# A change to a kernel

A Trainium2 kernel in Tile for eight cores. Each change is traced through the code before it is run; then its result is given, and at the end why.

## The inputs

From the reference program:

~~~python
kernel_name = 'mk_early_fusion_d1_tok_img768_r4_0e612b'
~~~

The reference program's inputs, by name, type and shape, before any split over the cores:

~~~text
x: bfloat16 [32, 3, 224, 224]
txt: bfloat16 [32, 77, 192]
L0_tok_W: bfloat16 [192, 3, 16, 16]
L0_tok_b: bfloat16 [192]
L0_attn_dw_w: bfloat16 [192, 1, 9]
L0_attn_pw_w: bfloat16 [12, 16, 16]
L0_attn_pw_b: bfloat16 [192]
L0_attn_ak_w: bfloat16 [12, 9, 16]
L0_attn_ak_b: bfloat16 [108]
L0_attn_pt_w: bfloat16 [192, 192]
L0_attn_pt_b: bfloat16 [192]
L0_ffn_Wg: bfloat16 [192, 8]
L0_ffn_W1: bfloat16 [8, 192, 1024]
L0_ffn_W2: bfloat16 [8, 512, 192]
~~~

## The kernel

This version passes the check below. Parts that the changes do not touch are left out, as marked.

~~~python
import numpy as np
import ml_dtypes
import concourse.bass as bass
import concourse.tile as tile
from concourse import mybir
from concourse.libnrt import PhysicalAddress
from concourse.replica_groups import get_dma_mask_from_physical
from concourse.libnrt import logical_to_physical_core_id
BF = mybir.dt.bfloat16
F32 = mybir.dt.float32
U32 = mybir.dt.uint32
I32 = mybir.dt.int32
ALU = mybir.AluOpType
ACTF = mybir.ActivationFunctionType
AX = mybir.AxisListType
NB = 4
L = 333
D = 192
T = 111
NT = 3
H = 12
KK = 9
IPG = 16
E = 8
HF = 512
CAP = int(1.2 * 32 * L / E)
REG = 768
CH = 256
RW = 196
BIG = 1 << 20
W = 400
def input_shard_spec():
    c = ("core_a", "core_b", "hbm")
    return {"x": (c, None, None, None), "txt": (c, None, None)}
def _hilbert(p):
    n = 1 << p
    pts = np.zeros((n * n, 2), dtype=np.int32)
# ... lines 38 to 53 left out
def _consts():
# ... lines 55 to 69 left out
    ut = np.zeros((128, 256), np.float32)
# ... lines 71 to 90 left out
    io = np.tile(np.arange(8, dtype=np.float32), (128, 1))
    z = np.zeros((128, 3 * 384), np.float32)
    z[0:98] = c["pm"]
    a = np.concatenate([si, mk, io], axis=1)
    b2 = np.concatenate([z, ut, val], axis=1)
    return (np.ascontiguousarray(a).astype(ml_dtypes.bfloat16),
            np.ascontiguousarray(b2).astype(ml_dtypes.bfloat16))
class Plan:
    HOP = 0.15
    EPS = 0.15
    def __init__(self, slots):
        self.free = {}
        self.slots = {k: [0.0] * n for k, n in slots.items()}
        self.done = {}
    def start(self, it):
        op = it["next"]
        if op[0] == "wait":
            if any(k not in self.done for k in op[1]):
                return None
            return max([it["t"]] + [self.done[k] for k in op[1]])
        if op[0] == "acq":
            h = sorted(self.slots[op[1]])
            return None if len(h) < op[2] else max(it["t"], h[op[2] - 1])
        return max(it["t"] + self.HOP, self.free.get(op[0], 0.0))
    def step(self, it):
        t = self.start(it)
        op = it["next"]
        if op[0] == "acq":
            self.slots[op[1]] = sorted(self.slots[op[1]])[op[2]:]
        elif op[0] != "wait":
            t += op[1]
            self.free[op[0]] = t
        it["t"] = t
        self.pull(it)
    def pull(self, it):
        while True:
            op = it["next"] = next(it["g"], None)
            if op is not None and op[0] == "rel":
                self.slots[op[1]] += [it["t"]] * op[2]
            elif op is not None and op[0] == "done":
                self.done[op[1]] = it["t"] + (op[2] if len(op) > 2 else 0.0)
            else:
                return
    def run(self, gens):
        live = []
        for pr, g in gens:
            it = {"g": g, "t": 0.0, "pr": pr}
            self.pull(it)
            live.append(it)
        while True:
            live = [it for it in live if it["next"] is not None]
            if not live:
                return
            c = [(self.start(it), it["pr"], i) for i, it in enumerate(live)]
            c = [x for x in c if x[0] is not None]
            t0 = min(x[0] for x in c)
            i = min((x for x in c if x[0] <= t0 + self.EPS), key=lambda x: (x[1], x[0]))[2]
            self.step(live[i])
def kernel(tc: tile.TileContext, ins: dict, outs: list) -> None:
# ... lines 150 to 152 left out
    V, A, G, P, S = nc.vector, nc.scalar, nc.gpsimd, nc.tensor, nc.sync
# ... lines 154 to 166 left out
    er = np.tile(np.arange(8, dtype=np.float32) * REG, (128, 1))
    dr_er = nc.inline_tensor(er, name="cst_er")
    xd = [nc.dram_tensor(f"xd{q}", [E * REG, RW], BF) for q in range(2)]
    yd = [nc.dram_tensor(f"yd{q}", [2 * L * 2, 192], BF) for q in range(2)]
    import contextlib
    with contextlib.ExitStack() as es:
        cp = es.enter_context(tc.sbuf_pool(name="consts", bufs=1))
        wk = es.enter_context(tc.sbuf_pool(name="work", bufs=3))
        sk = es.enter_context(tc.sbuf_pool(name="small", bufs=4))
        pk = es.enter_context(tc.sbuf_pool(name="prod", bufs=4))
        fk = es.enter_context(tc.sbuf_pool(name="ffn", bufs=3))
        f4 = es.enter_context(tc.sbuf_pool(name="ffn4", bufs=4))
        xk = es.enter_context(tc.sbuf_pool(name="slots", bufs=6))
        pmm = es.enter_context(tc.psum_pool(name="pmm", bufs=4))
        ptp = es.enter_context(tc.psum_pool(name="ptp", bufs=2))
        pff = es.enter_context(tc.psum_pool(name="pff", bufs=2))
        def ct(name, shape, dt=BF):
            return cp.tile(shape, dt, name=name)
        big = ct("big", [128, 8 * NB * NT * 192])
        RV = big[:].rearrange("p (r f) -> p r f", r=8)
        X = [big[:, b * 3136:(b + 1) * 3136].rearrange("p (h w) -> p h w", h=14) for b in range(NB)]
        Wn = big[:, 12544:14080].rearrange("p (c f) -> p c f", c=2)
        Wp = big[:, 14080:15616].rearrange("p (c j o) -> p c j o", c=2, j=8)
        WT = big[0:96, 16128:18176].rearrange("p (j o) -> p j o", j=8)
        xin = ins["x"]
        csa = ct("csa", [128, 152 + 36 + 8])
        A.dma_start(csa[:], dr_a[:])
        si, mk, io8 = csa[:, 0:152], csa[:, 152:188], csa[:, 188:196]
        ident = si[:, 8:136]
        wv = ins["L0_tok_W"].rearrange("o c y x -> o (c y x)")
        A.dma_start(Wn[:, 0, :], wv[0:128, :])
        A.dma_start(Wn[:, 1, :], wv[64:192, :])
        def load_x(b, sh, eng):
            for c in range(3):
                eng.dma_start(X[b][48 * sh + c * 16:48 * sh + c * 16 + 16, :, 0:224 - 8 * sh],
                              xin[b, c].rearrange("(ph py) w -> py ph w", py=16)[:, :, 8 * sh:224])
        def shift_x(b):
            flat = big[:, b * 3136:(b + 1) * 3136]
            S.dma_start(flat[48:96, 0:3128], flat[0:48, 8:3136])
# ... lines 206 to 214 left out
        ut = csb[:, 1152:1408]
# ... lines 216 to 222 left out
        with nc.allow_non_contiguous_dma(reason="small"):
# ... lines 224 to 243 left out
        with nc.allow_non_contiguous_dma(reason="small"):
# ... lines 245 to 259 left out
        WG = ct("WG", [128, 2, 8])
# ... lines 261 to 266 left out
        for c in range(2):
            for h in range(2):
                tp = ptp.tile([128, 1024], BF, name="tp")
# ... lines 270 to 272 left out
        HB = [ct(f"HB{b}", [128, NT, 192]) for b in range(NB)]
        XT0 = [ct(f"XT0_{b}", [128, W]) for b in range(NB)]
        XT1 = [ct(f"XT1_{q}", [128, W]) for q in range(NB // 2)]
        XN = [ct(f"XN{b}", [128, 640]) for b in range(NB)]
        H2 = HB
        XK = [ct(f"XK{b}", [128, NT, 2, RW]) for b in range(NB)]
        for t_ in (*XT0, *XT1):
            V.memset(t_[:, 0:4], 0.0)
            V.memset(t_[:, 388:W], 0.0)
        for t_ in XN:
# ... lines 283 to 286 left out
        OSB = ct("OSB", [128, NB, NT, 192])
        mh = ct("mh", [128, NT], F32)
        V.memset(mh[:], -0.5)
        TT = NB * NT
        OH = ct("OH", [128, TT, 16])
        WW = ct("WW", [128, TT, 2], F32)
        PS = ct("PS", [128, TT, 16], F32)
        DS = ct("DS", [128, TT, 2], U32)
        W1 = ct("W1", [128, E, 2, 1024])
        G.memset(W1[0:64, :, 1, :], 0.0)
        W2 = ct("W2", [128, E, 4, 192])
        for e in range(E):
            S.dma_start(W1[:, e, 0, :], ins["L0_ffn_W1"][e, 0:128, :])
            S.dma_start(W1[64:128, e, 1, :], ins["L0_ffn_W1"][e, 128:192, :])
            S.dma_start(W2[:, e, :, :], ins["L0_ffn_W2"][e].rearrange("(j p) d -> p j d", p=128))
        xz = ct("xz", [128, 3, RW])
        G.memset(xz[:], 0.0)
        G.memset(xz[:, :, 192:194].bitcast(I32), BIG)
        for q in range(2):
            S.dma_start(xd[q][:, :].rearrange("(p i r) w -> p i (r w)", i=16, r=3),
                        xz[:].rearrange("p r w -> p (r w)").unsqueeze(1).to_broadcast([128, 16, 3 * RW]))
        def layernorm(src, out_, nm):
            yield "DVE", 1.2
            st = sk.tile([128, NT, 6], F32, name="st" + nm)
            mv = sk.tile([128, NT, 2], F32, name="mv" + nm)
            for t in range(NT):
                V.bn_stats(st[:, t, :], src[:, t, :])
                V.bn_aggr(mv[:, t, :], st[:, t, :])
            rs = sk.tile([128, NT], F32, name="rs" + nm)
            rv = sk.tile([128, NT], F32, name="rv" + nm)
            V.tensor_scalar(rv[:], mv[:, :, 1], 1e-5, None, ALU.add)
            yield "POOL", 0.85
            G.tensor_tensor(rs[:], rv[:], mh[:], ALU.pow)
            yield "DVE", 0.1
            nb = sk.tile([128, NT], F32, name="nb" + nm)
            V.scalar_tensor_tensor(nb[:], mv[:, :, 0], -1.0, rs[:], ALU.mult, ALU.mult)
            yield "ACT", 1.3
            for t in range(NT):
                A.activation(out_(t), src[:, t, :], ACTF.Identity, bias=nb[:, t:t + 1], scale=rs[:, t:t + 1])
        def three():
            x0 = pmm.tile([128, 2, 256], F32, name="mm")
            x1 = pmm.tile([128, 2, 256], F32, name="mm")
            r = [x0[:, 0, 0:192], x0[:, 1, 0:192], x1[:, 0, 0:192]]
            return tuple(r) + (x0[:, :, 0:192],)
        def evac3(dst, src):
            A.copy(dst[:, 0:2], src[3])
            A.copy(dst[:, 2], src[2])
        def front(b):
            yT = wk.tile([128, 2, 196], BF, name="yT")
            yield "wait", [f"x{b}"]
            yield "acq", "ff", 1
            yield "PE", 2.4
            yps = pff.tile([128, 512], F32, name="ff")
            xv = X[b][0:96].rearrange("p h (w j) -> p j h w", j=16)
            for c in range(2):
                for j in range(8):
                    P.matmul(yps[:, c * 196:(c + 1) * 196], lhsT=WT[:, j, c * 128:(c + 1) * 128], rhs=xv[:, j, :, :],
                             start=(j == 0), stop=(j == 7))
            yield "ACT", 0.6
            for c in range(2):
                A.activation(yT[:, c, :], yps[:, c * 196:(c + 1) * 196], ACTF.Identity, bias=tokbf[:, c:c + 1])
            yield "rel", "ff", 1
            yield "acq", "tp", 1
            yield "PE", 0.45
            tp = ptp.tile([128, 1024], BF, name="tp")
            tpv = tp[0:98, 0:384].rearrange("p (a d) -> p a d", a=2)
            for a in range(2):
                P.transpose(tpv[:, a, 0:128], yT[:, 0, a * 98:(a + 1) * 98], ident)
                P.transpose(tpv[:, a, 64:192], yT[:, 1, a * 98:(a + 1) * 98], ident)
            yb = wk.tile([98, 2, 192], BF, name="yb")
            yield "DVE", 0.3
            V.tensor_copy(yb[:], tpv)
            yield "rel", "tp", 1
            yield "acq", "mm", 2
            yield "PE", 1.4
            hps = three()
            for t in range(NT):
                srcs = [(pm[0:98, a, t * 128:t * 128 + 128], yb[:, a, :]) for a in range(2)]
                srcs.append((pm[0:77, 2, t * 128:t * 128 + 128], txt[:, b, :]))
                for i, (l_, r_) in enumerate(srcs):
                    P.matmul(hps[t], lhsT=l_, rhs=r_, start=(i == 0), stop=(i == len(srcs) - 1))
            yield "ACT", 0.6
            evac3(HB[b], hps)
            yield "rel", "mm", 2
            yield from layernorm(HB[b], lambda t: XN[b][:, t * 192:t * 192 + 192], "1")
            lo = 64 if b % 2 else 128
            qq = 64 * (b % 2)
            for src, dst, r0, r1 in ((0, XT0[b], 0, 128), (lo, XT1[b // 2], qq, qq + 64)):
                yield "acq", "tp", 1
                yield "PE", 0.2
                tp = ptp.tile([128, 1024], BF, name="tp")
                for t in range(NT):
                    P.transpose(tp[:, t * 128:t * 128 + 128], XN[b][:, t * 192 + src:t * 192 + src + 128], ident)
                yield "ACT", 0.38
                A.copy(dst[r0:r1, 4:388].rearrange("c (p t) -> c t p", t=NT),
                       tp[r0:r1, 0:384].rearrange("c (t p) -> c t p", t=NT))
                yield "rel", "tp", 1
            yield "done", f"front{b}"
        CW = ct("CW", [128, 9, 2, 128])
        AK = ct("AK", [128, 3, 108])
        AKB = ct("AKB", [128, 108])
        PTW = ct("PTW", [128, 3, 192])
        PTB = ct("PTB", [128, 192])
# ... lines 390 to 397 left out
        def prep():
            yield "wait", ["small"]
            yield "acq", "tp", 2
            yield "DVE", 0.7
            V.tensor_tensor(bdT[:, 0, :].rearrange("p (h i) -> p h i", i=16),
                            mk[:, 0:12].unsqueeze(2).to_broadcast([128, 12, 16]),
                            pwn[:, 0, :].unsqueeze(1).to_broadcast([128, 12, 16]), ALU.mult)
            V.tensor_tensor(bdT[0:64, 1, :].rearrange("p (h i) -> p h i", i=16),
                            mk[0:64, 12:24].unsqueeze(2).to_broadcast([64, 12, 16]),
                            pwn[0:64, 1, :].unsqueeze(1).to_broadcast([64, 12, 16]), ALU.mult)
            tp = ptp.tile([128, 1024], BF, name="tp")
            P.transpose(tp[:, 0:128], bdT[:, 0, 0:128], ident)
            V.tensor_copy(bd[:, 0, :], tp[:, 0:128])
            for p in range(2):
                tp = ptp.tile([128, 1024], BF, name="tp")
                P.transpose(tp[64 * p:64 * p + 64, 0:64], bdT[0:64, 1, 128:192], ident[0:64, 0:64])
                V.tensor_copy(bd[64 * p:64 * p + 64, 1, 64 * p:64 * p + 64], tp[64 * p:64 * p + 64, 0:64])
            yield "rel", "tp", 2
            yield "DVE", 3.0
            for k in range(9):
                for c in range(2):
                    V.tensor_scalar(CW[:, k, c, :], bd[:, c, :], dwf[:, c, k:k + 1], None, ALU.mult)
            yield "acq", "tp", 2
            yield "DVE", 1.2
            V.tensor_tensor(akT[:].rearrange("p (h i) -> p h i", i=16),
                            mk[0:108, 24:36].unsqueeze(2).to_broadcast([108, 12, 16]),
                            akn[:].unsqueeze(1).to_broadcast([108, 12, 16]), ALU.mult)
            tp = ptp.tile([128, 1024], BF, name="tp")
            P.transpose(tp[:, 0:108], akT[:, 0:128], ident[0:108, 0:108])
            V.tensor_copy(AK[:, 0, :].rearrange("p (k h) -> p k h", h=12),
                          tp[:, 0:108].rearrange("p (h k) -> p k h", k=9))
            for p in range(2):
                tp = ptp.tile([128, 1024], BF, name="tp")
                P.transpose(tp[64 * p:64 * p + 64, 0:108], akT[:, 128:192], ident[0:108, 0:108])
                V.tensor_copy(AK[64 * p:64 * p + 64, 1 + p, :].rearrange("p (k h) -> p k h", h=12),
                              tp[64 * p:64 * p + 64, 0:108].rearrange("p (h k) -> p k h", k=9))
            V.tensor_copy(AKB[0:1, :].rearrange("p (k h) -> p k h", h=12),
                          akbr[:].rearrange("p (h k) -> p k h", k=9))
            yield "DVE", 2.0
            tp = ptp.tile([128, 1024], BF, name="tp")
            P.transpose(tp[:, 0:128], ptn[:, 0, 0:128], ident)
            P.transpose(tp[:, 128:192], ptn[0:64, 1, 0:128], ident[0:64, 0:64])
            V.tensor_copy(PTW[:, 0, :].rearrange("p (d h) -> p d h", h=12),
                          tp[:, 0:192].rearrange("p (h d) -> p d h", d=16))
            for p in range(2):
                tp = ptp.tile([128, 1024], BF, name="tp")
                P.transpose(tp[64 * p:64 * p + 64, 0:128], ptn[:, 0, 128:192], ident)
                P.transpose(tp[64 * p:64 * p + 64, 128:192], ptn[0:64, 1, 128:192], ident[0:64, 0:64])
                V.tensor_copy(PTW[64 * p:64 * p + 64, 1 + p, :].rearrange("p (d h) -> p d h", h=12),
                              tp[64 * p:64 * p + 64, 0:192].rearrange("p (h d) -> p d h", d=16))
            V.tensor_copy(PTB[0:1, :].rearrange("p (d h) -> p d h", h=12),
                          ptbr[:].rearrange("p (h d) -> p d h", d=16))
            yield "rel", "tp", 2
            yield "done", "prep"
        CA = {}
# ... lines 453 to 457 left out
        def conv(q):
            ca = ca_[q] = {}
            yield "wait", [f"front{2 * q}", f"front{2 * q + 1}", "prep"]
            for key, xt in (((0, XT0[2 * q])), ((1, XT0[2 * q + 1])), ((2, XT1[q]))):
                yield "acq", "ff", 1
                yield "PE", 1.6
                cps = pff.tile([128, 512], F32, name="ff")
                c = 1 if key == 2 else 0
                for k in range(9):
                    P.matmul(cps[:, 0:333], lhsT=CW[:, k, c, :], rhs=xt[:, k:k + 333], start=(k == 0), stop=(k == 8))
                ca[key] = CA[(q, key)]
                yield "DVE", 0.5
                V.scalar_tensor_tensor(ca[key][:, :, 0:T].rearrange("c t p -> c p t"),
                                       cps[:, 0:333].rearrange("c (p t) -> c p t", t=NT), pwbf[:, c:c + 1],
                                       xt[:, 4:337].rearrange("c (p t) -> c p t", t=NT), ALU.add, ALU.mult)
                yield "rel", "ff", 1
            yield "done", f"conv{q}"
        def attn(b):
            q, p = b // 2, b % 2
            yield "wait", [f"conv{q}"]
            ca = ca_[q]
            yield "acq", "img", 1
            yield "acq", "mm", 2
            yield "PE", 0.8
            vps = three()
            for t in range(NT):
                ls = slice(4 + t, 4 + t + 382, 3)
                P.matmul(vps[t], lhsT=XT0[b][:, ls], rhs=PTW[:, 0, :], start=True, stop=False)
                P.matmul(vps[t], lhsT=XT1[q][:, ls], rhs=PTW[:, 1 + p, :], start=False, stop=False)
                P.matmul(vps[t], lhsT=val[:, 0:128], rhs=PTB[:], start=False, stop=True)
            vs = wk.tile([128, NT, 192], BF, name="vs")
            yield "ACT", 0.6
            evac3(vs, vps)
            yield "rel", "mm", 2
            yield "acq", "mm", 1
            yield "PE", 0.45
            kps = pmm.tile([128, 512], F32, name="mm")
            for t in range(NT):
                kv = kps[:, t * 108:(t + 1) * 108]
                P.matmul(kv, lhsT=ca[p][:, t, :], rhs=AK[:, 0, :], start=True, stop=False)
                P.matmul(kv, lhsT=ca[2][:, t, :], rhs=AK[:, 1 + p, :], start=False, stop=False)
                P.matmul(kv, lhsT=val[:, 128:256], rhs=AKB[:], start=False, stop=True)
            kview = kps[:, 0:324].rearrange("p (t k h) -> p t k h", k=9, h=12)
            mx = sk.tile([128, NT, 12], F32, name="mx")
            yield "DVE", 0.85
            V.tensor_reduce(mx[:], kps[:, 0:324].rearrange("p (t k h) -> p t h k", k=9, h=12), AX.X, ALU.max)
            ks = wk.tile([128, NT, 9, 12], F32, name="ks")
            V.tensor_tensor(ks[:], kview, mx[:].unsqueeze(2).to_broadcast([128, NT, 9, 12]), ALU.subtract)
            ex = wk.tile([128, NT, 9, 12], BF, name="ex")
            yield "rel", "mm", 1
            yield "ACT", 0.36
            A.activation(ex[:], ks[:], ACTF.Exp)
            yield "DVE", 0.95
            sm = sk.tile([128, NT, 12], F32, name="sm")
            V.tensor_reduce(sm[:], ex[:].rearrange("p t k h -> p t h k"), AX.X, ALU.add)
            rc = sk.tile([128, NT, 12], BF, name="rc")
            with nc.allow_low_precision(reason="softmax weights are bf16"):
                V.reciprocal(rc[:], sm[:])
            wt = wk.tile([128, NT, 9, 12], BF, name="wt")
            V.tensor_tensor(wt[:], ex[:], rc[:].unsqueeze(2).to_broadcast([128, NT, 9, 12]), ALU.mult)
            yield "acq", "mm", 1
            yield "PE", 0.65
            sps = pmm.tile([128, 512], F32, name="mm")
            for k in range(9):
                for t in range(NT):
                    s, u = divmod(t + k - 4, 3)
                    P.matmul(sps[:, (k * 3 + u) * 12:(k * 3 + u) * 12 + 12], lhsT=si[:, 8 - s:136 - s], rhs=wt[:, t, k, :],
                             start=True, stop=True)
            ws = wk.tile([128, 9, NT, 12], BF, name="ws")
            yield "ACT", 0.35
            A.copy(ws[:], sps[:, 0:324].rearrange("p (k t h) -> p k t h", k=9, t=NT))
            yield "rel", "mm", 1
            yield "acq", "mm", 2
            yield "PE", 0.4
            aps = three()
            P.matmul(aps[3], lhsT=ident, rhs=HB[b][:, 0:2, :].rearrange("p t (h d) -> p t d h", d=16), start=True, stop=False)
            P.matmul(aps[2], lhsT=ident, rhs=HB[b][:, 2, :].rearrange("p (h d) -> p d h", d=16), start=True, stop=False)
            last = [max(x for x in range(9) if ((6 - x) % 3 == 2) == w) for w in (False, True)]
            for u in range(NT):
                yield "acq", "pr", 1
                yield "DVE", 0.97
                pr = pk.tile([128, 9, 16, 12], BF, name="pr")
# ... lines 540 to 550 left out
            yield "rel", "img", 1
            yield "rel", "mm", 2
            yield from layernorm(H2[b], lambda t: XK[b][:, t, 0, 0:192], "2")
            x2 = wk.tile([128, 2, NT, 128], BF, name="x2")
            for c in range(2):
                yield "acq", "tp", 1
                yield "PE", 0.2
                tp = ptp.tile([128, 1024], BF, name="tp")
                for t in range(NT):
                    P.transpose(tp[:, t * 128:t * 128 + 128], XK[b][:, t, 0, c * 64:c * 64 + 128], ident)
                yield "ACT", 0.38
                A.copy(x2[:, c, :, :], tp[:, 0:384].rearrange("p (t n) -> p t n", t=NT))
                yield "rel", "tp", 1
            yield "acq", "mm", 1
            yield "PE", 0.2
            lps = pmm.tile([128, 512], F32, name="mm")
            for t in range(NT):
                for c in range(2):
                    P.matmul(lps[:, t * 8:t * 8 + 8], lhsT=x2[:, c, t, :], rhs=WG[:, c, :], start=(c == 0), stop=(c == 1))
            yield "DVE", 1.2
            lg = sk.tile([128, NT, 8], F32, name="lg")
            V.tensor_copy(lg[:], lps[:, 0:24].rearrange("p (t e) -> p t e", t=NT))
            m8 = sk.tile([128, NT, 8], F32, name="m8")
            i8 = sk.tile([128, NT, 8], U32, name="i8")
            for t in range(NT):
                V.max(m8[:, t, :], lg[:, t, :])
                V.max_index(i8[:, t, :], m8[:, t, :], lg[:, t, :])
            ts = slice(b * NT, (b + 1) * NT)
            fi = sk.tile([128, NT, 2], F32, name="fi")
            V.tensor_copy(fi[:], i8[:, :, 0:2])
            oh = OH[:, ts, :].rearrange("p t (k e) -> p t k e", k=2)
            V.tensor_tensor(oh, fi[:].unsqueeze(3).to_broadcast([128, NT, 2, 8]),
                            io8.unsqueeze(1).unsqueeze(1).to_broadcast([128, NT, 2, 8]), ALU.is_equal)
            V.tensor_tensor(WW[:, ts, 0], m8[:, :, 1], m8[:, :, 0], ALU.subtract)
            yield "rel", "mm", 1
            yield "acq", "mm", 1
            yield "PE", 0.25
            pps = pmm.tile([128, 512], F32, name="mm")
            def rep(tt, n):
                return OH[0:T, tt, :].unsqueeze(1).to_broadcast([T, n, 16])
            mms = [(ut[0:T, 0:128], rep(b * NT + u, NT), 0) for u in range(NT)]
            mms += [(ident[0:T], rep(b * NT + u, NT - 1 - u), u + 1) for u in range(NT - 1)]
            if p:
                mms += [(ut[0:T, 128:256], rep((b - 1) * NT + u, NT), 0) for u in range(NT)]
            for i, (l_, r_, t0) in enumerate(mms):
                P.matmul(pps[:, t0 * 16:48], lhsT=l_, rhs=r_, start=(i == 0), stop=(i == len(mms) - 1))
            yield "DVE", 0.65
            V.tensor_copy(PS[:, ts, :], pps[:, 0:48].rearrange("p (t f) -> p t f", t=NT))
            sp = sk.tile([128, NT, 8], F32, name="sp")
            V.tensor_tensor(sp[:], PS[:, ts, 0:8], PS[:, ts, 8:16], ALU.add)
            V.tensor_tensor(sp[:], sp[:], ert[:].unsqueeze(1).to_broadcast([128, NT, 8]), ALU.add)
            sq = sk.tile([128, NT, 2, 8], F32, name="sq")
            V.tensor_tensor(sq[:], oh, sp[:].unsqueeze(2).to_broadcast([128, NT, 2, 8]), ALU.mult)
            sd = sk.tile([128, NT, 2], F32, name="sd")
# ... lines 605 to 610 left out
            for t in range(NT):
                for k in range(2):
                    yield "POOL", 0.95
                    i_ = G.indirect_dma_start(
                        xd[q][:, :], bass.IndirectOffsetOnAxis(ap=DS[0:T, b * NT + t, k:k + 1], axis=0),
                        XK[b][0:T, t, k, :], None)
                    tc.declare_no_dep(i_.ins, group=f"xd{q}", reason="slots are distinct")
                    tc.add_to_no_dep_group(f"xd{q}", i_.ins)
            yield "done", f"disp{b}", 2.0
        XS = {}
        def loads(q):
            yield "wait", [f"disp{2 * q}", f"disp{2 * q + 1}"]
            for e in range(E):
                yield "acq", "xs", 1
                yield "SP", 0.6
                xs = XS[(q, e)] = xk.tile([128, 2, RW], BF, name="xs")
                S.dma_start(xs[:], xd[q][e * REG:e * REG + CH, :].rearrange("(p c) w -> p c w", c=2))
                yield "done", f"load{q}{e}", 2.3
        def expert(q, e):
            yield "wait", [f"load{q}{e}"]
            xs = XS[(q, e)]
            def pt(pool, nm, dt=F32):
                return pool.tile([128, 2, 512 if dt == BF else 256], dt, name=nm)
            yield "acq", "exp", 1
            yield "acq", "tp", 1
            yield "PE", 0.3
            tx = pt(ptp, "tp", BF)
            for c in range(2):
                for h in range(2):
                    P.transpose(tx[:, h, c * 128:(c + 1) * 128], xs[:, c, h * 64:h * 64 + 128], ident)
            yield "ACT", 0.5
            xg = f4.tile([128, 2, 256], BF, name="xg")
            A.copy(xg[:], tx[:, :, 0:256])
            yield "rel", "tp", 1
            yield "acq", "act", 1
            act = fk.tile([128, 4, 256], BF, name="act")
            for j2 in range(2):
                yield "acq", "ff", 1
                yield "acq", "mm", 1
                yield "PE", 1.07
                gp = pt(pff, "ff")
                hp = pt(pmm, "mm")
                for dst, off in ((gp, 512), (hp, 0)):
                    for i in range(2):
                        j = 2 * j2 + i
                        for c in range(2):
                            P.matmul(dst[:, i, :], lhsT=W1[:, e, c, off + j * 128:off + (j + 1) * 128],
                                     rhs=xg[:, c, :], start=(c == 0), stop=(c == 1))
                yield "ACT", 0.5
                sl = fk.tile([128, 2, 256], BF, name="sl")
                A.activation(sl[:], gp[:], ACTF.Silu)
                yield "rel", "ff", 1
                yield "DVE", 0.6
                V.tensor_tensor(act[:, 2 * j2:2 * j2 + 2, :], hp[:], sl[:], ALU.mult)
                yield "rel", "mm", 1
            yield "acq", "mm", 1
            yield "PE", 0.85
            yp = pt(pmm, "mm")
            for c in range(2):
                for j in range(4):
                    P.matmul(yp[:, c, 0:192], lhsT=act[:, j, c * 128:(c + 1) * 128], rhs=W2[:, e, j, :],
                             start=(j == 0), stop=(j == 3))
            yield "DVE", 0.47
            ys = f4.tile([128, 2, 192], BF, name="ys")
            V.tensor_copy(ys[:], yp[:, :, 0:192])
            yield "rel", "act", 1
            yield "rel", "mm", 1
            for c in range(2):
                yield "POOL", 0.95
                i_ = G.indirect_dma_start(
                    yd[q][:, :], bass.IndirectOffsetOnAxis(ap=xs[:, c, 192:194].bitcast(U32), axis=0),
                    ys[:, c, :], None, oob_is_err=False)
                tc.declare_no_dep(i_.ins, group=f"yd{q}", reason="rows are distinct")
                tc.add_to_no_dep_group(f"yd{q}", i_.ins)
            yield "rel", "exp", 1
            yield "rel", "xs", 1
            yield "done", f"exp{q}{e}", 2.0
        WE = ct("WE", [128, TT, 2], F32)
        def capacity():
            yield "wait", [f"route{b}" for b in range(NB)]
            yield "acq", "mm", 1
            yield "PE", 0.4
            cps_ = pmm.tile([128, 512], F32, name="mm")
            for t in range(TT):
                n = T
                h0 = 16 * (t // 6)
                P.matmul(cps_[:, h0:h0 + 16], lhsT=ut[0:n, 128:256], rhs=OH[0:n, t, :], start=(t % 6 == 0), stop=(t % 6 == 5))
            yield "DVE", 0.2
            ch = ct("ch", [128, 2, 16], F32)
            V.tensor_copy(ch[:], cps_[:, 0:32].rearrange("p (a f) -> p a f", a=2))
            cnt = ct("cnt", [1, 16], F32)
            V.tensor_tensor(cnt[:], ch[0:1, 0, :], ch[0:1, 1, :], ALU.add)
            every = ct("every", [1, 8, 16], F32)
            yield "wait", ["disp3"]
            yield "rel", "mm", 1
            yield "POOL", 6.0
            cc = ccs[0] = es.enter_context(tc.collective(replica_groups=[list(range(8))], shared_outs=[every[:], RV], sems=4))
            inc = cc.remote_dma_broadcast_einops(every[:], cnt[:], remote_sem=cc.sems[3], repeat="R p f -> S p R f")
            cc.wait_inc(cc.sems[3], inc, acquire=[every[:]])
            yield "DVE", 0.3
            em = ct("em", [1, 8, 16], F32)
            V.tensor_tensor(em[:], every[:], rmask[:].rearrange("p (r f) -> p r f", r=8), ALU.mult)
            bs = ct("bs", [1, 16], F32)
            V.tensor_reduce(bs[:], em[:].rearrange("p r f -> p f r"), AX.X, ALU.add)
            onef = ct("onef", [1, 128], F32)
            G.memset(onef[:], 1.0)
            yield "acq", "mm", 1
            yield "PE", 0.1
            bps = pmm.tile([128, 512], F32, name="mm")
            P.matmul(bps[:, 0:16], lhsT=onef[:], rhs=bs[:], start=True, stop=True)
            yield "DVE", 1.3
            base = ct("base", [128, 2, 16], F32)
            V.tensor_copy(base[:, 0, :], bps[:, 0:16])
            V.tensor_tensor(base[:, 1, :], base[:, 0, :], ch[:, 0, :], ALU.add)
            pos = ct("pos", [128, TT, 16], F32)
            V.tensor_tensor(pos[:].rearrange("p (a t) f -> p a t f", a=2), PS[:].rearrange("p (a t) f -> p a t f", a=2),
                            base[:].unsqueeze(2).to_broadcast([128, 2, 6, 16]), ALU.add)
            V.tensor_tensor(pos[:], pos[:], OH[:], ALU.mult)
            kp = ct("kp", [128, TT, 2], F32)
            V.tensor_reduce(kp[:], pos[:].rearrange("p t (k e) -> p t k e", k=2), AX.X, ALU.add)
            V.tensor_scalar(kp[:], kp[:], float(CAP), None, ALU.is_lt)
            yield "rel", "mm", 1
            yield "ACT", 1.6
            ed = ct("ed", [128, TT], F32)
            A.activation(ed[:], WW[:, :, 0], ACTF.Exp)
            yield "DVE", 0.5
            dn = ct("dn", [128, TT], F32)
            V.tensor_scalar(dn[:], ed[:], 1.0, None, ALU.add)
            V.reciprocal(dn[:], dn[:])
            V.tensor_tensor(WE[:, :, 1], ed[:], dn[:], ALU.mult)
            V.tensor_copy(WE[:, :, 0], dn[:])
            V.tensor_tensor(WE[:], WE[:], kp[:], ALU.mult)
            yield "done", "cap"
        ccs = {}
        def combine(b):
            q, p = b // 2, b % 2
            yield "wait", ["cap"] + [f"exp{q}{e}" for e in range(E)]
            yield "SP", 3.0
            yy = pk.tile([128, 9, 16, 12], BF, name="pr")[:].rearrange("p a b c -> p (a b c)")[:, 0:1152].rearrange("p (t k d) -> p t k d", t=NT, k=2)
            S.dma_start(yy[0:T].rearrange("p t k d -> p (t k d)"),
                        yd[q][p * 2 * L:(p + 1) * 2 * L, :].rearrange("(p r) d -> p (r d)", p=T))
            for t in range(NT):
                n = T
                tt = b * NT + t
                yield "DVE", 0.7
                ac = wk.tile([128, 192], F32, name="ac")
                V.scalar_tensor_tensor(ac[0:n], yy[0:n, t, 0, :], WE[0:n, tt, 0:1], H2[b][0:n, t, :], ALU.mult, ALU.add)
                V.scalar_tensor_tensor(OSB[0:n, b, t, :], yy[0:n, t, 1, :], WE[0:n, tt, 1:2], ac[0:n], ALU.mult, ALU.add)
        ov = out.rearrange("(r b) (p t) d -> b p r (t d)", b=NB, t=NT)
        def arms(engines):
            for arm in tc.SwitchCoreId(engines, n=256):
                me = arm.logical % 8
                l0 = arm.logical - me
                yield arm, me, [logical_to_physical_core_id(l0 + r, arm.node_id_4) for r in range(8)]
        def send(arm, me, phys, sem, b0, b1):
            pa = PhysicalAddress.from_phys(phys[0], node_id=arm.node_id_4)
            ccs[0].remote_dma(RV[0:T, me, b0 * 576:b1 * 576], OSB[0:T, b0:b1].rearrange("p b t d -> p (b t d)"),
                          remote_sem=ccs[0].sems[sem], pid=pa.pnc, routing_id=pa.rid,
                          dma_engine_mask=get_dma_mask_from_physical(phys[me], phys[0]))
        def store(phys, sem, b0, b1):
            tot = 0
            for r in range(1, 8):
                tot += bin(get_dma_mask_from_physical(phys[r], phys[0])).count("1")
            for b in range(b0, b1):
                S.dma_start(ov[b, :, 0], OSB[0:T, b].rearrange("p t d -> p (t d)"))
            ccs[0].wait_inc(ccs[0].sems[sem], tot, acquire=[RV[:, :, b0 * 576:b1 * 576]])
            for b in range(b0, b1):
                S.dma_start(ov[b, :, 1:8], RV[0:T, 1:8, b * 576:(b + 1) * 576])
        Pool, SP = mybir.EngineType.Pool, mybir.EngineType.SP
        def stream(*gens):
            for g in gens:
                yield from g
        ET = mybir.EngineType
        plan = Plan({"mm": 4, "tp": 2, "ff": 2, "img": 3, "exp": 4, "act": 3, "xs": 6, "pr": 4})
        man = {ET.PE, ET.Activation, ET.DVE, ET.Pool}
        LATE = 5
        plan.done.update(x0=17.5, x1=21.5, x2=22.5, x3=24.0, small=17.0)
        plan.free.update(PE=17.0, ACT=17.0, DVE=17.0, POOL=17.0)
        with tc.manual_schedule(engines=man):
            plan.run([(0, front(0)), (1, front(1)), (2, prep()), (3, front(2)), (4, front(3)),
                      (5, conv(0)), (6, attn(0)), (7, attn(1)), (8, conv(1)), (9, attn(2)), (10, attn(3)),
                      (11, loads(0)),
                      (11, stream(*[expert(0, e) for e in range(0, E, 4)])),
                      (12, stream(*[expert(0, e) for e in range(1, E, 4)])),
                      (13, stream(*[expert(0, e) for e in range(2, E, 4)])),
                      (13, stream(*[expert(0, e) for e in range(3, E, 4)])),
                      (14, capacity()), (14, loads(1)),
                      (15, stream(*[expert(1, e) for e in range(0, LATE, 4)])),
                      (16, stream(*[expert(1, e) for e in range(1, LATE, 4)])),
                      (17, stream(*[expert(1, e) for e in range(2, LATE, 4)])),
                      (17, stream(*[expert(1, e) for e in range(3, LATE, 4)])),
                      (18, stream(combine(0), combine(1)))])
        for arm, me, phys in arms([Pool, SP]):
            if me:
                send(arm, me, phys, 0, 0, 2)
            else:
                ccs[0].wait_entry_barrier(synchronizes=[RV])
                store(phys, 0, 0, 2)
        with tc.manual_schedule(engines=man):
            plan.run([(e, expert(1, e)) for e in range(LATE, E)] + [(20, combine(2)), (21, combine(3))])
        for arm, me, phys in arms([Pool, SP]):
            if me:
                send(arm, me, phys, 1, 2, 3)
                send(arm, me, phys, 2, 3, 4)
            else:
                store(phys, 1, 2, 3)
                store(phys, 2, 3, 4)
~~~

## The check

Each version is built for the chip and then run in the instruction-level simulator with its race detector on. The run must end, and the outputs must be finite and agree with the reference within bounds. A version can fail by a data race, a semaphore race, a deadlock, NaN or inf, wrong values, a read of memory that it has not written, or a refusal by the build. The simulator fills memory that was never written with NaN and refuses most reads of bytes that still belong to an earlier tile. Tile gives a tile its slot at its first write; tiles of one tag take their slots in the order in which the code first writes them, while other ready work may be reordered; a deadlock over slots is found when the kernel is built. The race detector takes semaphore waits and drains, with what follows from them, as order. Queue order serves between TensorE's matmuls and transposes, except in the row-tile case below; on another engine it does not order a compute instruction's write after an earlier compute instruction's read, whatever the distance. It also counts as data races, when nothing orders them, two engines on one PSUM bank and 32-partition quadrant, reads included; two matmuls from different row tiles of one tiling mode into one bank and quadrant; and two Pool instructions in which different Q7 cores both read or both write the same 16 partitions, the cores being counted from each operand's start partition. A wait on an engine's compute instruction covers its earlier compute instructions. Most reads of SBUF or PSUM bytes last written under another tensor's name are refused, padding included.

## Change 1, to the kernel above

~~~diff
--- before.py
+++ after.py
@@ -102,6 +102,12 @@
         self.free = {}
         self.slots = {k: [0.0] * n for k, n in slots.items()}
         self.done = {}
+        self.banks = list(range(slots["mm"]))
+        self.cur = None
+    def take(self):
+        k = self.banks.pop(0)
+        self.cur["banks"].append(k)
+        return k
     def start(self, it):
         op = it["next"]
         if op[0] == "wait":
@@ -123,9 +129,13 @@
         it["t"] = t
         self.pull(it)
     def pull(self, it):
+        self.cur = it
         while True:
             op = it["next"] = next(it["g"], None)
             if op is not None and op[0] == "rel":
+                if op[1] == "mm":
+                    self.banks += it["banks"]
+                    it["banks"] = []
                 self.slots[op[1]] += [it["t"]] * op[2]
             elif op is not None and op[0] == "done":
                 self.done[op[1]] = it["t"] + (op[2] if len(op) > 2 else 0.0)
@@ -134,7 +144,7 @@
     def run(self, gens):
         live = []
         for pr, g in gens:
-            it = {"g": g, "t": 0.0, "pr": pr}
+            it = {"g": g, "t": 0.0, "pr": pr, "banks": []}
             self.pull(it)
             live.append(it)
         while True:
@@ -177,7 +187,7 @@
         fk = es.enter_context(tc.sbuf_pool(name="ffn", bufs=3))
         f4 = es.enter_context(tc.sbuf_pool(name="ffn4", bufs=4))
         xk = es.enter_context(tc.sbuf_pool(name="slots", bufs=6))
-        pmm = es.enter_context(tc.psum_pool(name="pmm", bufs=4))
+        pmm = es.enter_context(tc.psum_pool(name="pmm", bufs=1))
         ptp = es.enter_context(tc.psum_pool(name="ptp", bufs=2))
         pff = es.enter_context(tc.psum_pool(name="pff", bufs=2))
         def ct(name, shape, dt=BF):
@@ -305,6 +315,18 @@
         for q in range(2):
             S.dma_start(xd[q][:, :].rearrange("(p i r) w -> p i (r w)", i=16, r=3),
                         xz[:].rearrange("p r w -> p (r w)").unsqueeze(1).to_broadcast([128, 16, 3 * RW]))
+        MM = [pmm.tile([128, 512], F32, name=f"mm{i}") for i in range(4)]
+        turn = [0, 0]
+        plan = Plan({"mm": 4, "tp": 2, "ff": 2, "img": 3, "exp": 4, "act": 3, "xs": 6, "pr": 4})
+        for m in MM:
+            V.memset(m[:], 0.0)
+        def bank():
+            return MM[plan.take()][:]
+        def bank2():
+            return bank().rearrange("p (a f) -> p a f", a=2)
+        SL = [ct(f"SL{i}", [128, 2, 256]) for i in range(3)]
+        for t_ in SL:
+            G.memset(t_[:], 0.0)
         def layernorm(src, out_, nm):
             yield "DVE", 1.2
             st = sk.tile([128, NT, 6], F32, name="st" + nm)
@@ -324,8 +346,7 @@
             for t in range(NT):
                 A.activation(out_(t), src[:, t, :], ACTF.Identity, bias=nb[:, t:t + 1], scale=rs[:, t:t + 1])
         def three():
-            x0 = pmm.tile([128, 2, 256], F32, name="mm")
-            x1 = pmm.tile([128, 2, 256], F32, name="mm")
+            x0, x1 = bank2(), bank2()
             r = [x0[:, 0, 0:192], x0[:, 1, 0:192], x1[:, 0, 0:192]]
             return tuple(r) + (x0[:, :, 0:192],)
         def evac3(dst, src):
@@ -491,7 +512,7 @@
             yield "rel", "mm", 2
             yield "acq", "mm", 1
             yield "PE", 0.45
-            kps = pmm.tile([128, 512], F32, name="mm")
+            kps = bank()
             for t in range(NT):
                 kv = kps[:, t * 108:(t + 1) * 108]
                 P.matmul(kv, lhsT=ca[p][:, t, :], rhs=AK[:, 0, :], start=True, stop=False)
@@ -517,7 +538,7 @@
             V.tensor_tensor(wt[:], ex[:], rc[:].unsqueeze(2).to_broadcast([128, NT, 9, 12]), ALU.mult)
             yield "acq", "mm", 1
             yield "PE", 0.65
-            sps = pmm.tile([128, 512], F32, name="mm")
+            sps = bank()
             for k in range(9):
                 for t in range(NT):
                     s, u = divmod(t + k - 4, 3)
@@ -563,7 +584,7 @@
                 yield "rel", "tp", 1
             yield "acq", "mm", 1
             yield "PE", 0.2
-            lps = pmm.tile([128, 512], F32, name="mm")
+            lps = bank()
             for t in range(NT):
                 for c in range(2):
                     P.matmul(lps[:, t * 8:t * 8 + 8], lhsT=x2[:, c, t, :], rhs=WG[:, c, :], start=(c == 0), stop=(c == 1))
@@ -585,7 +606,7 @@
             yield "rel", "mm", 1
             yield "acq", "mm", 1
             yield "PE", 0.25
-            pps = pmm.tile([128, 512], F32, name="mm")
+            pps = bank()
             def rep(tt, n):
                 return OH[0:T, tt, :].unsqueeze(1).to_broadcast([T, n, 16])
             mms = [(ut[0:T, 0:128], rep(b * NT + u, NT), 0) for u in range(NT)]
@@ -626,15 +647,46 @@
                 xs = XS[(q, e)] = xk.tile([128, 2, RW], BF, name="xs")
                 S.dma_start(xs[:], xd[q][e * REG:e * REG + CH, :].rearrange("(p c) w -> p c w", c=2))
                 yield "done", f"load{q}{e}", 2.3
+        CN = [ct(f"CN{q}", [128, 8], F32) for q in range(2)]
+        CM = ct("CM", [1, 2, 8], I32)
+        CO = ct("CO", [1, 2, 8], I32)
+        CX = ct("CX", [1, 2], I32)
+        CXX = ct("CXX", [1, 1], I32)
+        REGS = {}
+        def counts(q):
+            yield "wait", [f"route{2 * q}", f"route{2 * q + 1}"]
+            yield "acq", "mm", 1
+            yield "PE", 0.4
+            cps = bank()
+            for k in range(2):
+                for t in range(6):
+                    P.matmul(cps[:, 0:8], lhsT=ut[0:T, 128:256], rhs=OH[0:T, 6 * q + t, 8 * k:8 * k + 8],
+                             start=(k == 0 and t == 0), stop=(k == 1 and t == 5))
+            yield "DVE", 0.7
+            V.tensor_copy(CN[q][:], cps[:, 0:8])
+            hf = sk.tile([1, 8], F32, name="hf")
+            V.tensor_scalar(hf[:], CN[q][0:1, :], 0.5, 0.25, ALU.mult, ALU.add)
+            V.tensor_scalar(hf[:], hf[:], 1.0, 128.0, ALU.max, ALU.min)
+            V.tensor_copy(CM[:, q, :], hf[:])
+            V.tensor_copy(CO[:, q, :], CN[q][0:1, :])
+            with nc.allow_low_precision(reason="integers"):
+                V.tensor_reduce(CX[:, q:q + 1], CN[q][0:1, :], AX.X, ALU.max)
+            yield "rel", "mm", 1
+            for eng, ty in ((P, mybir.EngineType.PE), (A, mybir.EngineType.Activation)):
+                yield "PE" if eng is P else "ACT", 0.8
+                for e in range(E):
+                    REGS[(q, e, ty)] = nc.values_load(CM[0:1, q, e:e + 1], engines=[ty], min_val=1, max_val=128,
+                                                      skip_runtime_bounds_check_because="clamped above")
+            yield "done", f"cnt{q}", 0.3
+        SHP, SHA = P.shape_register(0), A.shape_register(0)
         def expert(q, e):
-            yield "wait", [f"load{q}{e}"]
+            yield "wait", [f"load{q}{e}", f"cnt{q}"]
             xs = XS[(q, e)]
-            def pt(pool, nm, dt=F32):
-                return pool.tile([128, 2, 512 if dt == BF else 256], dt, name=nm)
+            mp, ma = REGS[(q, e, mybir.EngineType.PE)], REGS[(q, e, mybir.EngineType.Activation)]
             yield "acq", "exp", 1
             yield "acq", "tp", 1
             yield "PE", 0.3
-            tx = pt(ptp, "tp", BF)
+            tx = ptp.tile([128, 2, 512], BF, name="tp")
             for c in range(2):
                 for h in range(2):
                     P.transpose(tx[:, h, c * 128:(c + 1) * 128], xs[:, c, h * 64:h * 64 + 128], ident)
@@ -647,25 +699,31 @@
             for j2 in range(2):
                 yield "acq", "ff", 1
                 yield "acq", "mm", 1
-                yield "PE", 1.07
-                gp = pt(pff, "ff")
-                hp = pt(pmm, "mm")
+                yield "PE", 0.85
+                gp = pff.tile([128, 2, 256], F32, name="ff")
+                hp = bank2()
+                P.move_shape([SHP], [[(1, mp), (128, 2)]])
                 for dst, off in ((gp, 512), (hp, 0)):
                     for i in range(2):
                         j = 2 * j2 + i
                         for c in range(2):
-                            P.matmul(dst[:, i, :], lhsT=W1[:, e, c, off + j * 128:off + (j + 1) * 128],
-                                     rhs=xg[:, c, :], start=(c == 0), stop=(c == 1))
-                yield "ACT", 0.5
-                sl = fk.tile([128, 2, 256], BF, name="sl")
-                A.activation(sl[:], gp[:], ACTF.Silu)
+                            P.matmul(dst[:, i, :].rearrange("p (c n) -> p c n", c=2).shape_from_register(SHP),
+                                     W1[:, e, c, off + j * 128:off + (j + 1) * 128],
+                                     xg[:, c, :].rearrange("p (c n) -> p c n", c=2).shape_from_register(SHP),
+                                     start=(c == 0), stop=(c == 1))
+                yield "ACT", 0.4
+                turn[1] += 1
+                sl = SL[turn[1] % 3]
+                A.move_shape([SHA], [[(1, ma), (128, 4)]])
+                A.activation(sl[:].rearrange("p i (c n) -> p (i c) n", c=2).shape_from_register(SHA),
+                             gp[:].rearrange("p i (c n) -> p (i c) n", c=2).shape_from_register(SHA), ACTF.Silu)
                 yield "rel", "ff", 1
                 yield "DVE", 0.6
-                V.tensor_tensor(act[:, 2 * j2:2 * j2 + 2, :], hp[:], sl[:], ALU.mult)
+                V.tensor_tensor(act[:, 2 * j2:2 * j2 + 2, :], hp, sl[:], ALU.mult)
                 yield "rel", "mm", 1
             yield "acq", "mm", 1
             yield "PE", 0.85
-            yp = pt(pmm, "mm")
+            yp = bank2()
             for c in range(2):
                 for j in range(4):
                     P.matmul(yp[:, c, 0:192], lhsT=act[:, j, c * 128:(c + 1) * 128], rhs=W2[:, e, j, :],
@@ -685,12 +743,51 @@
             yield "rel", "exp", 1
             yield "rel", "xs", 1
             yield "done", f"exp{q}{e}", 2.0
+        vx = ct("vx", [128, 2, RW])
+        vg = ct("vg", [128, 2, 256])
+        va = ct("va", [128, 4, 256])
+        vl = ct("vl", [128, 256])
+        vy = ct("vy", [128, 2, 192])
+        def overflow():
+            v = nc.values_load(CXX[:], min_val=0, max_val=2 * L, skip_runtime_bounds_check_because="a count of tokens")
+            B0, B1 = MM[0], MM[1]
+            with tc.If(v > CH):
+                for q in range(2):
+                    for e in range(E):
+                        n = nc.values_load(CO[0:1, q, e:e + 1], min_val=0, max_val=2 * L,
+                                           skip_runtime_bounds_check_because="a count of tokens")
+                        for m in range(1, 3):
+                            with tc.If(n > m * CH):
+                                S.dma_start(vx[:], xd[q][e * REG + m * CH:e * REG + (m + 1) * CH, :]
+                                            .rearrange("(p c) w -> p c w", c=2))
+                                tx = B0[:].bitcast(BF).rearrange("p (h f) -> p h f", h=2)
+                                for c in range(2):
+                                    for h in range(2):
+                                        P.transpose(tx[:, h, c * 128:(c + 1) * 128], vx[:, c, h * 64:h * 64 + 128], ident)
+                                A.copy(vg[:], tx[:, :, 0:256])
+                                for j in range(4):
+                                    for dst, off in ((B0, 512), (B1, 0)):
+                                        for c in range(2):
+                                            P.matmul(dst[:, 0:256], lhsT=W1[:, e, c, off + j * 128:off + (j + 1) * 128],
+                                                     rhs=vg[:, c, :], start=(c == 0), stop=(c == 1))
+                                    A.activation(vl[:], B0[:, 0:256], ACTF.Silu)
+                                    V.tensor_tensor(va[:, j, :], B1[:, 0:256], vl[:], ALU.mult)
+                                yp = B0[:].rearrange("p (c f) -> p c f", c=2)
+                                for c in range(2):
+                                    for j in range(4):
+                                        P.matmul(yp[:, c, 0:192], lhsT=va[:, j, c * 128:(c + 1) * 128], rhs=W2[:, e, j, :],
+                                                 start=(j == 0), stop=(j == 3))
+                                V.tensor_copy(vy[:], yp[:, :, 0:192])
+                                for c in range(2):
+                                    G.indirect_dma_start(
+                                        yd[q][:, :], bass.IndirectOffsetOnAxis(ap=vx[:, c, 192:194].bitcast(U32), axis=0),
+                                        vy[:, c, :], None, oob_is_err=False)
         WE = ct("WE", [128, TT, 2], F32)
         def capacity():
-            yield "wait", [f"route{b}" for b in range(NB)]
+            yield "wait", ["cnt0", "cnt1"]
             yield "acq", "mm", 1
             yield "PE", 0.4
-            cps_ = pmm.tile([128, 512], F32, name="mm")
+            cps_ = bank()
             for t in range(TT):
                 n = T
                 h0 = 16 * (t // 6)
@@ -700,6 +797,7 @@
             V.tensor_copy(ch[:], cps_[:, 0:32].rearrange("p (a f) -> p a f", a=2))
             cnt = ct("cnt", [1, 16], F32)
             V.tensor_tensor(cnt[:], ch[0:1, 0, :], ch[0:1, 1, :], ALU.add)
+            V.tensor_tensor(CXX[:], CX[:, 0:1], CX[:, 1:2], ALU.max)
             every = ct("every", [1, 8, 16], F32)
             yield "wait", ["disp3"]
             yield "rel", "mm", 1
@@ -716,7 +814,7 @@
             G.memset(onef[:], 1.0)
             yield "acq", "mm", 1
             yield "PE", 0.1
-            bps = pmm.tile([128, 512], F32, name="mm")
+            bps = bank()
             P.matmul(bps[:, 0:16], lhsT=onef[:], rhs=bs[:], start=True, stop=True)
             yield "DVE", 1.3
             base = ct("base", [128, 2, 16], F32)
@@ -781,25 +879,26 @@
             for g in gens:
                 yield from g
         ET = mybir.EngineType
-        plan = Plan({"mm": 4, "tp": 2, "ff": 2, "img": 3, "exp": 4, "act": 3, "xs": 6, "pr": 4})
         man = {ET.PE, ET.Activation, ET.DVE, ET.Pool}
-        LATE = 5
+        LATE, MID = 4, 6
         plan.done.update(x0=17.5, x1=21.5, x2=22.5, x3=24.0, small=17.0)
         plan.free.update(PE=17.0, ACT=17.0, DVE=17.0, POOL=17.0)
         with tc.manual_schedule(engines=man):
             plan.run([(0, front(0)), (1, front(1)), (2, prep()), (3, front(2)), (4, front(3)),
                       (5, conv(0)), (6, attn(0)), (7, attn(1)), (8, conv(1)), (9, attn(2)), (10, attn(3)),
-                      (11, loads(0)),
+                      (11, counts(0)), (11, loads(0)),
                       (11, stream(*[expert(0, e) for e in range(0, E, 4)])),
                       (12, stream(*[expert(0, e) for e in range(1, E, 4)])),
                       (13, stream(*[expert(0, e) for e in range(2, E, 4)])),
                       (13, stream(*[expert(0, e) for e in range(3, E, 4)])),
-                      (14, capacity()), (14, loads(1)),
+                      (14, counts(1)), (14, capacity()), (14, loads(1)),
                       (15, stream(*[expert(1, e) for e in range(0, LATE, 4)])),
                       (16, stream(*[expert(1, e) for e in range(1, LATE, 4)])),
                       (17, stream(*[expert(1, e) for e in range(2, LATE, 4)])),
-                      (17, stream(*[expert(1, e) for e in range(3, LATE, 4)])),
-                      (18, stream(combine(0), combine(1)))])
+                      (17, stream(*[expert(1, e) for e in range(3, LATE, 4)]))])
+        overflow()
+        with tc.manual_schedule(engines=man):
+            plan.run([(15, stream(*[expert(1, e) for e in range(LATE, MID)])), (16, stream(combine(0), combine(1)))])
         for arm, me, phys in arms([Pool, SP]):
             if me:
                 send(arm, me, phys, 0, 0, 2)
@@ -807,7 +906,7 @@
                 ccs[0].wait_entry_barrier(synchronizes=[RV])
                 store(phys, 0, 0, 2)
         with tc.manual_schedule(engines=man):
-            plan.run([(e, expert(1, e)) for e in range(LATE, E)] + [(20, combine(2)), (21, combine(3))])
+            plan.run([(e, expert(1, e)) for e in range(MID, E)] + [(20, combine(2)), (21, combine(3))])
         for arm, me, phys in arms([Pool, SP]):
             if me:
                 send(arm, me, phys, 1, 2, 3)
~~~

### Trace

1. Hunks in order:
   - `Plan` gains `banks`, `cur`, `take`; a `rel` of "mm" returns the generator's banks.
   - `pmm` goes to `bufs=1`, with four named tiles `mm0..mm3`, memset by DVE.
   - `SL0..2` (SBUF, zeroed by Pool) replace the `sl` tag.
   - `three`, `kps`, `sps`, `lps`, `pps`, `cps_`, `bps`, `hp`, `yp` become bank views.
   - `counts(q)` writes `CN`, `CM`, `CO`, `CX` and registers on PE and ACT.
   - `expert` uses shape registers `SHP`, `SHA` on matmuls and Silu.
   - `overflow` is added with `vx vg va vl vy` and `MM[0]`, `MM[1]`.
   - `capacity` waits on `cnt0/1` and writes `CXX`.
   - `LATE` becomes 4, `MID` 6; the first run is split around `overflow()`.

2. PSUM space. Each `mm{i}` is 512 × 4 = 2048 bytes, one bank. Four names at `bufs=1` give 4 banks, plus 2 for `tp` and 2 for `ff`: 8 of 8. `tx` is 2 × 512 × 2 = 2048 bytes. It fits.

3. Can `take` pop an empty list? `acq` removes a slot before the generator reaches its `bank()`, and `rel` returns banks and slot times in the same `pull`. So free banks are never fewer than free slots. `three()` takes two after `"acq", "mm", 2`. First trip: front(0) takes banks 0,1; front(1) can take 2,3; the first returns 0,1 at its `rel`. `attn` takes 2, then 1, 1, 2, 1, 1, each released before the next `acq`. `self.cur = it` is set before every `next`, so the bank is charged to the right generator; `stream` shares one `it` and runs its experts in series.

4. Is a bank handed over before its last reader is emitted? For `hp`, `V.tensor_tensor(act..., hp, sl[:], ALU.mult)` is traced before `yield "rel", "mm", 1`; for `kps`, both DVE readers precede the `rel`. The next writer is traced later on the same named tile, so Tile adds the wait. All waits point to earlier traced instructions, and the manual engines keep that order, so no cycle arises here.

5. Accumulation flags. In `hp` the i=0 pair finishes before i=1 starts with `start=True`, which clears bits over the bank but not data, by the Trainium skill's PSUM page. c=1 adds only to columns c=0 has just set. In `counts`, only (k=0, t=0) starts and all 12 matmuls hit columns 0:8. Sound.

6. Does `m` cover the tokens? Loads use `(p c) w` with c=2, so slot 2p+c lands on partition p. With n slots, c=0 holds ceil(n/2) rows. `hf = 0.5n + 0.25`, clamped to 1..128: n=166 gives 83.25, 83 needed; n=167 gives 83.75, 84 needed; n=256 gives 128 after the clamp. A rounding conversion gives exactly that; truncation would give 83 for 167 and lose a token. The Trainium skill does not state the conversion's rounding. The added quarter makes sense only for rounding to nearest, so this stays a small risk of wrong values.

7. Do counts match slots? `pps` sums earlier partitions over all three t, plus the same partition's earlier t, plus the previous image for p=1, so positions are contiguous per q and expert. `counts` sums six tiles and both k halves. They match if `ut[0:T,128:256]` is ones, the use `capacity` already makes of it; the builder of `ut` is partly left out.

8. Shape-register operands. `[(1, mp), (128, 2)]` is mp columns at step 1, two halves at step 128, matching `(c n)` of a 256-column view; ACT uses four halves over `p (i c) n`. Output and moving operand use the same register. SHP is overwritten per j2, but move and matmuls are traced consecutively on PE under manual order; SHA likewise on ACT. `mp` and `ma` come from the same `CM` word, so Silu reads just the `gp` columns PE wrote; the unwritten tail of the rotating `ff` slot is not read.

9. The whole-tile read `V.tensor_tensor(act..., hp, sl[:])`: who wrote the tail? `hp` belongs to `mm{i}`, memset to 0 over all 512 columns and later written only under that name. `sl` is `SL{i}`, zeroed whole. Stale values there are finite logits, counts or products. The garbage goes into `act` columns n ≥ m, each of which becomes only its own row of `yp`. Those rows carry index BIG from `xz`, and the scatter with `oob_is_err=False` drops them. Only one input is in PSUM. Closed.

10. `SL` rotation. `turn[1]` rises at emission, and the fourth Silu rewrites a buffer DVE read three trips earlier. The tile is a tracked constant, so Tile places the write-after-read wait.

11. Register loads. `CM` is fully written for q before `values_load`, and `cnt{q}` is done after both engines' loads; experts wait on it. PE and ACT each load 8 values per q, 16 in all; across the `If` only those of experts (1,4) to (1,7) are still needed. The Trainium skill does not say how many registers exist; build refusal is possible but not shown.

12. `overflow`. `CXX` is written in `capacity`, in the first run. Original loads covered only 256 slots, so either branch is legal: when taken, row blocks 256..511 and 512..767 lie within REG=768. B0 passes transposes, then a copy to `vg`, then matmuls; each reuse is a tracked dependency on one bank. Its scatters to `yd` are outside the no-dep group, so they order against experts and `combine`. All mm banks are back: every generator in the first run has ended.

13. Scheduling across the split. `loads(1)` needs 8 `xs` slots of 6; experts (1,0) to (1,3) free four in the first run, so slots 6 and 7 are filled before `overflow`. Run two has experts 4,5 with loads done and `cap` done; run three has 6,7. Besides `cap`, `combine(0)` needs only `exp0*`. `Plan.run` never finds an empty candidate list.

14. SBUF growth. `SL` 3072 bytes equals the removed `sl`, 3 × 1024. The `v*` tiles add 784 + 1024 + 2048 + 512 + 768 = 5136 bytes, counts little. Printed big tiles (`big` 36864, `W1` 32768, `pr` 13824, `W2` 12288, work near 25 KiB) stay well below 208 KiB.

15. Weighing. No certain fault was found. The open risks are conversion rounding and builder limits on registers or on an `If` inside an open collective. The riskiest access is the full read of partly written `hp`, closed by `V.memset(m[:], 0.0)` on named banks and by the BIG index. The forecast is a pass.

Verdict before the run: it passes the check (chance of passing: 73 in 100).

### Result

The version passed the check.

## Why change 1 passed

A near version deadlocked:

~~~text
concourse.bass_interp.DeadlockException: Deadlock detected!
Tile xs_2570 (needed by I-2561, BassTileConditionalBlock from kernel.py::742) is waiting for a slot of tag 'xs' (without tag= or offset=, a tile's tag is its name) of pool 'slots' (bufs=6); only 4 of that tag's slots are held (by xs_2330, xs_2348, xs_2434, xs_2502), but this control-flow block can't start until as many are free as its body uses.
If the tiles on a line above must be live at the same time, raise bufs= for their tag or give some of them another tag.
Core 0, ins I-4373, InstDMACopy from kernel.py::817 deadlocked waiting for instruction I-2960, InstDMACopy from kernel.py::731 to complete in instruction I-4373
[cut]
~~~

From that version to this one (the hunks that bear on the fault; 5 others are left out):

~~~diff
--- before.py
+++ after.py
@@ -670,11 +680,8 @@
             yield "done", f"cnt{q}", 0.3
         SHP, SHA = P.shape_register(0), A.shape_register(0)
-        def expert(q, e, main=True, xs=None):
-            if main:
-                yield "wait", [f"load{q}{e}", f"cnt{q}"]
-                xs = XS[(q, e)]
-                mp, ma = REGS[(q, e, mybir.EngineType.PE)], REGS[(q, e, mybir.EngineType.Activation)]
-            else:
-                mp = ma = 128
+        def expert(q, e):
+            yield "wait", [f"load{q}{e}", f"cnt{q}"]
+            xs = XS[(q, e)]
+            mp, ma = REGS[(q, e, mybir.EngineType.PE)], REGS[(q, e, mybir.EngineType.Activation)]
             yield "acq", "exp", 1
             yield "acq", "tp", 1
@@ -732,12 +739,17 @@
                     yd[q][:, :], bass.IndirectOffsetOnAxis(ap=xs[:, c, 192:194].bitcast(U32), axis=0),
                     ys[:, c, :], None, oob_is_err=False)
-                if main:
-                    tc.declare_no_dep(i_.ins, group=f"yd{q}", reason="rows are distinct")
-                    tc.add_to_no_dep_group(f"yd{q}", i_.ins)
+                tc.declare_no_dep(i_.ins, group=f"yd{q}", reason="rows are distinct")
+                tc.add_to_no_dep_group(f"yd{q}", i_.ins)
             yield "rel", "exp", 1
             yield "rel", "xs", 1
             yield "done", f"exp{q}{e}", 2.0
+        vx = ct("vx", [128, 2, RW])
+        vg = ct("vg", [128, 2, 256])
+        va = ct("va", [128, 4, 256])
+        vl = ct("vl", [128, 256])
+        vy = ct("vy", [128, 2, 192])
         def overflow():
             v = nc.values_load(CXX[:], min_val=0, max_val=2 * L, skip_runtime_bounds_check_because="a count of tokens")
+            B0, B1 = MM[0], MM[1]
             with tc.If(v > CH):
                 for q in range(2):
@@ -747,9 +759,28 @@
                         for m in range(1, 3):
                             with tc.If(n > m * CH):
-                                xs = xk.tile([128, 2, RW], BF, name="xs")
-                                S.dma_start(xs[:], xd[q][e * REG + m * CH:e * REG + (m + 1) * CH, :]
+                                S.dma_start(vx[:], xd[q][e * REG + m * CH:e * REG + (m + 1) * CH, :]
                                             .rearrange("(p c) w -> p c w", c=2))
-                                for _ in expert(q, e, False, xs):
-                                    pass
+                                tx = B0[:].bitcast(BF).rearrange("p (h f) -> p h f", h=2)
+                                for c in range(2):
+                                    for h in range(2):
+                                        P.transpose(tx[:, h, c * 128:(c + 1) * 128], vx[:, c, h * 64:h * 64 + 128], ident)
+                                A.copy(vg[:], tx[:, :, 0:256])
+                                for j in range(4):
+                                    for dst, off in ((B0, 512), (B1, 0)):
+                                        for c in range(2):
+                                            P.matmul(dst[:, 0:256], lhsT=W1[:, e, c, off + j * 128:off + (j + 1) * 128],
+                                                     rhs=vg[:, c, :], start=(c == 0), stop=(c == 1))
+                                    A.activation(vl[:], B0[:, 0:256], ACTF.Silu)
+                                    V.tensor_tensor(va[:, j, :], B1[:, 0:256], vl[:], ALU.mult)
+                                yp = B0[:].rearrange("p (c f) -> p c f", c=2)
+                                for c in range(2):
+                                    for j in range(4):
+                                        P.matmul(yp[:, c, 0:192], lhsT=va[:, j, c * 128:(c + 1) * 128], rhs=W2[:, e, j, :],
+                                                 start=(j == 0), stop=(j == 3))
+                                V.tensor_copy(vy[:], yp[:, :, 0:192])
+                                for c in range(2):
+                                    G.indirect_dma_start(
+                                        yd[q][:, :], bass.IndirectOffsetOnAxis(ap=vx[:, c, 192:194].bitcast(U32), axis=0),
+                                        vy[:, c, :], None, oob_is_err=False)
         WE = ct("WE", [128, TT, 2], F32)
         def capacity():
~~~

The easiest place to break was the `xs` tag at the `overflow()` boundary. `loads(1)` fills eight `xs` tiles in the first run, and with `LATE` = 4 only experts 0 to 3 of q=1 run there. Four tiles stay held for experts 4 to 7, which are traced after the conditional block. Six slots minus four leaves two.

The near version's body called `xk.tile([128, 2, RW], BF, name="xs")` inside `tc.If`, at 2 × 8 × 2 = 32 places. Its message names "only 4 of that tag's slots" held and says the block "can't start until as many are free as its body uses". That rule, from the message, decides the case. The body's number is not printed; it must exceed two. The four named tiles are likely those of experts 4 to 7, whose releases sit behind the block, so neither side moves.

The passing version takes no `xs` slot in the body. `vx = ct("vx", [128, 2, RW])` and `vg`, `va`, `vl`, `vy` are first written there, so they get their slots there, but each has a tag of its own in the `consts` pool, whose one slot no other tile holds. `B0, B1 = MM[0], MM[1]` are named banks that already have their slots from the memset. The block therefore waits for no slot held by a tile that is released only behind it. The near version never became a program, so its behaviour on a chip does not arise. Chip run of the passing version: not run.

The trace in hindsight. Step 13 came nearest to the deciding place: it counted eight loads on six slots and four experts before `overflow`, which leaves the four tiles the message lists. Step 12 traced the body's bank reuse. Neither asked what pool slots a conditional body needs, so the near version's deadlock was avoided by constants that step 14 only added up: 784 + 1024 + 2048 + 512 + 768 = 5136 bytes, correct.

The pass settles step 11's register doubt and step 15's builder doubt for this build. It settles step 6's rounding doubt only for these inputs in the simulator; the chip's conversion was not run. Step 7 rested on the partly left-out builder of `ut`.

To carry over. When a conditional block is placed between a prefetch and its consumers, count the slots of each tag still held there and check that the block's body needs no more than remain; a tile with a tag of its own, which no other tile uses, finds its slot free.
